# One transformer layer: causal attention, then a routed mixture of experts

A Trainium2 kernel in raw Bass, and a series of changes to it. Each change is traced through the code, then its result is given.

Each engine runs its own program in one Block: straight-line work for batch 0, a runtime loop over batches 1 to NB - 2 that takes two batches per trip, and straight-line work for the last batch. In the attention part PE makes scores, transposed probabilities, head outputs and projections in PSUM, ACT takes exponentials and copies banks out, the vector engine masks, divides, normalises and adds residuals into `x_sb`, and Pool computes reciprocal square roots with a power. Most float32 products are formed from a high and a low part of each operand. The expert part then routes the tokens of each batch, runs eight experts into `y_bank` and adds the result to `x_sb`, which Sync stores. All order between engines, and much of it within one engine, comes from semaphores, most with counts linear in the batch number.

## The inputs

The reference program's inputs, by name, type and shape:

~~~text
L0_attn_x: float32 [8, 512, 256]
L0_attn_W_K: float32 [16, 64, 256]
L0_attn_W_Q: float32 [16, 64, 256]
L0_attn_W_V: float32 [16, 64, 256]
L0_attn_W_O: float32 [256, 1024]
L0_ffn_gate_w: float32 [256, 8]
L0_ffn_w1: float32 [8, 256, 128]
L0_ffn_b1: float32 [8, 128]
L0_ffn_w2: float32 [8, 128, 256]
L0_ffn_b2: float32 [8, 256]
~~~

## The kernel

This version passes the check below. Parts that the changes do not touch are left out, as marked.

~~~python
from contextlib import ExitStack
import concourse.bass as bass
from concourse import mybir
ALU = mybir.AluOpType
ACT = mybir.ActivationFunctionType
AX = mybir.AxisListType
F32 = mybir.dt.float32
F32R = mybir.dt.float32r
P = 128
BANK = 512
NEG = 10000000000.0
EPS = 1e-5
EULER = 2.718281828459045
FLT_MAX = 3.4028234e38
def span(start, size):
    return bass.ds(start, size)
def wait(eng, sem, b, per_batch, k):
    if isinstance(b, int):
        if b * per_batch + k > 0:
            eng.wait_ge(sem, b * per_batch + k)
    else:
        eng.wait_ge(sem, b * per_batch + k)
def wait_alone(eng, sem, b, per_batch, k, passed):
    wait(eng, sem, b, per_batch, k)
    if not isinstance(b, int):
        eng.sem_inc(passed, 1)
def build_layer(nc, x, wq_t, wk_t, wv_t, wo_t, gate_w, w1, b1_t, w2, b2, out):
    NB, SEQ, D = x.shape
    F = wq_t.shape[1]
    NE, _, CAP = w1.shape
    DH = 64
    NH = F // DH
    NPAIR = NH // 2
    NT = SEQ // P
    NC = D // P
    NG = F // P
    HALF = NPAIR // 2
    SCALE = DH ** -0.5
    SW = P * NT * (NT + 1) // 2
    WSZ = NC * F
    assert SEQ == BANK and CAP == P and NC * F == NG * D == NE * NC * CAP == NE * D
    assert NT == 4 and NPAIR == 8 and NC == 2 and NB % 2 == 0 and NE == 8
    S_AT = [P * t * (t + 1) // 2 for t in range(NT)]
    PT_AT = {0: 0, 1: 512, 3: 896, 2: 1024}
    PT_UNITS = [((0,), 512), ((1, 3), 512), ((2,), 256)]
    SC_UNITS = [((3,), (0,)), ((2,), (0,)), ((1, 0), (0, 256))]
    AUX = 14
    K_V1, K_O1, K_XNT, K_V0, K_O0 = (0, 3, 4, 5), (1, 2), (6, 7), (8, 11, 12, 13), (9, 10)
    def aux_k(b, k):
        return 4 + k - (1 if isinstance(b, int) and b == NB - 1 and k > 8 else 0)
    aux_o1_last = AUX * (NB - 1) + aux_k(NB - 1, K_O0[1]) + 1
    aux_moe = aux_o1_last + 2
    with ExitStack() as ctx:
        def sb(name, shape, dt=F32):
            return ctx.enter_context(nc.sbuf_tensor(name, shape, dt))
        def bank(name):
            return ctx.enter_context(nc.psum_tensor(name, [P, BANK], F32))
        def sem(name):
            return ctx.enter_context(nc.semaphore(name))
# ... lines 60 to 97 left out
        def w_part(i, part):
            return w_split[:, (2 * i + part) * WSZ:(2 * i + part + 1) * WSZ]
# ... lines 100 to 177 left out
        XNT_SLOTS = [(3, 1), (4, 0)]
        V0_SLOTS = [(4, 1), (6, 0), (6, 1), (7, 0)]
        O0_SLOTS = [(5, 0), (5, 1)]
        STATS_SLOT, NORM_SLOT = (0, 0), (1, 0)
        MOE_STATS_SLOT = (4, 1)
        GATES_SLOT, W1_SLOT, W2_SLOT = (5, 0), (6, 0), (7, 0)
        LOGIT_SLOT, LOGIT_BACK_SLOT, SELECT_SLOT = (6, 0), (6, 1), (7, 1)
        def after(slot):
            p, ab = slot
            return (p, 1) if ab == 0 else (p + 1, 0)
        XNT_EXPERTS = [0, 2]
        LOGITS_AT, LOGIT_BACK_AT, SELT_AT = 3, 3, 7
        ROUTE_TAIL_AT = 6
        ROUTE = 12
        ROUTE_HEAD = 2
        def wait_z_used(eng, b, p):
            if p >= 0:
                wait(eng, aux_ready, b, AUX, aux_k(b, (K_O1 if p < HALF else K_O0)[1]) + 1)
            elif isinstance(b, int):
                wait(eng, aux_ready, b - 1, AUX, aux_k(b - 1, K_O0[1]) + 1)
            else:
                wait(eng, aux_ready, b, AUX, aux_k(b, K_O0[1]) + 1 - AUX)
        block = ctx.enter_context(nc.Block())
        def batches(eng, body):
            with eng.Fori(1, NB - 2, 2) as i:
                body(i, 1)
                body(i + 1, 0)
        def x_tiles(b, t, n):
            return x_sb[:, span(b * (NT * D) + t * D, n * D)]
        w_raw = [pt_sb[:, i % 2, :, 0:WSZ // 2] for i in range(2)]
        @block.sync
        def _(sp):
# ... lines 210 to 229 left out
            def duplicate(b, per, k, buf):
                wait_alone(sp, kq_lo, b, 2 * per, 2 * k + 1, passed)
                wait(sp, d_dup, b, 32 * per, 32 * k)
                for head, (src, dst) in enumerate(((0, 64), (64, 0))):
                    sp.dma_start(k_dup[dst:dst + 64, buf, head, :, :].bitcast(F32),
                                 k_dup[src:src + 64, buf, head, :, :].bitcast(F32)).then_inc(d_dup, 16)
            def batch(b, first_pair=1, last_pair=NPAIR):
                for p in range(first_pair, last_pair + 1):
                    duplicate(b, NPAIR, p, p % 2)
# ... lines 239 to 254 left out
            with sp.Fori(0, NB) as m:
                sp.wait_ge(res_ready, 2 * m + 2)
                sp.dma_start(out[span(m, 1)].rearrange("b (t p) d -> p (b t) d", p=P),
                             x_tiles(m, 0, NT).rearrange("p (t d) -> p t d", t=NT)).then_inc(d_out, 16)
            sp.wait_ge(d_out, 16 * NB)
        @block.gpsimd
        def _(pool):
            pool.memset(minus_half[:, :], -0.5).then_inc(const_set, 1)
            pool.memset(euler[:, :], EULER).then_inc(const_set, 1)
            pool.memset(ident[:, :], 0.0).then_inc(const_set, 1)
            pool.memset(mask[:, :], 0.0).then_inc(const_set, 1)
            pool.memset(before[:, :, :], 1.0).then_inc(const_set, 1)
            pool.memset(sel_pad[:, :, :], 0.0).then_inc(const_set, 1)
            pool.memset(gate_raw[:, :, :], 0.0).then_inc(const_set, 1)
            pool.wait_ge(const_set, 7)
            pool.affine_select(out=ident[:, :], in_=ident[:, :], compare_op=ALU.not_equal, fill=1.0,
                               base=0, pattern=[[-1, P]], channel_multiplier=1).then_inc(const_set, 1)
            pool.affine_select(out=mask[:, SEQ - P:SEQ], in_=mask[:, SEQ - P:SEQ], compare_op=ALU.is_ge,
                               fill=-NEG, base=0, pattern=[[-1, P]], channel_multiplier=1).then_inc(const_set, 1)
            pool.affine_select(out=before[:, :, :], in_=before[:, :, :], compare_op=ALU.is_ge, fill=0.0,
                               base=-1, pattern=[[1, NE], [-1, NE]], channel_multiplier=0).then_inc(const_set, 1)
            def rsqrt(c, k):
                wait_alone(pool, ln_step, c, 2, 2 * k + 2, passed)
                pool.tensor_scalar(var_eps[:, :], bn_mv[:, :, 1], EPS, None, ALU.add).then_inc(pool_step, 1)
                wait(pool, pool_step, c, 1, k + 1)
                pool.tensor_tensor(rstd[:, :], var_eps[:, :], minus_half[:, :], ALU.pow).then_inc(rstd_ready, 1)
            def rsqrt_moe(c, k):
                b = c + k
                wait_alone(pool, ln_moe_step, c, 2, 2 * k + 2, passed)
                pool.tensor_scalar(var_moe[:, :], mv_moe[:, :, 1], EPS, None, ALU.add)\
                    .then_inc(moe_pool_step, 1)
                wait(pool, moe_pool_step, c, 1, k + 1)
                pool.tensor_tensor(rstd_moe[:, span(b * NT, NT)], var_moe[:, :], minus_half[:, :], ALU.pow)\
                    .then_inc(rstd_moe_ready, 1)
            def route_exp_part(m, k):
                wait(pool, route_step, m, ROUTE, ROUTE * k + ROUTE_HEAD)
                pool.tensor_tensor(gate[:, :, :].rearrange("p t e -> p (t e)"), euler[:, :],
                                   logit[:, :, :].rearrange("p t e -> p (t e)"), ALU.pow).then_inc(route_exp, 1)
            def batch(b, q):
                rsqrt(b, 1)
                rsqrt_moe(b, -1)
            rsqrt(0, 0)
            rsqrt(0, 1)
            batches(pool, batch)
            pool.wait_ge(aux_ready, AUX * (NB - 1) + aux_k(NB - 1, K_XNT[1]) + 1)
            pool.memset(b2_raw, 0.0).then_inc(zero_set, 1)
            rsqrt_moe(NB - 1, -1)
            route_exp_part(0, 0)
            rsqrt_moe(NB, -1)
            route_exp_part(0, 1)
            batches(pool, lambda m, q: route_exp_part(m, 1))
        @block.scalar
        def _(act):
            def weight_hi(i, src, dst, landed, count, done):
                act.wait_ge(landed, count)
                act.activation(dst, src, ACT.Copy).then_inc(done, 1)
            def xnt_hi(b, per, k, u, buf):
                wait(act, aux_ready, b, per, k + 1)
                act.activation(xnT[:, buf, 0, u, :], aux_bank[:, :], ACT.Copy).then_inc(xn_hi, 1)
            def v_unit(b, k, half, t):
                wait(act, aux_ready, b, AUX, aux_k(b, k) + 1)
                act.activation(v_sb[:, t, half * SEQ:(half + 1) * SEQ], aux_bank[:, :], ACT.Copy)\
                   .then_inc(aux_free, 1)
            def k_hi(b, p, buf):
                wait(act, kq_ready, b, 2 * NPAIR, 2 * p + 1)
                wait(act, d_dup, b, 32 * NPAIR, 32 * (p - 1))
                for head in range(2):
                    r = slice(64 * head, 64 * head + 64)
                    last = act.activation(k_dup[r, buf, head, 0, :], kq_bank[r, :], ACT.Copy)
                last.then_inc(kq_hi, 1)
            def q_hi(b, p, buf):
                wait(act, kq_ready, b, 2 * NPAIR, 2 * p + 2)
                for head in range(2):
                    r = slice(64 * head, 64 * head + 64)
                    last = act.activation(q_stk[r, buf, head, :], kq_bank[r, :], ACT.Copy)
                last.then_inc(kq_hi, 1)
            def exps(b, h, order):
                for t in order:
                    wait(act, sc_masked, b, 4 * NH, 4 * h + NT - t)
                    s = s_sb[:, h % 2, S_AT[t]:S_AT[t] + P * (t + 1)]
                    act.activation(s, s, ACT.Exp, bias=neg_max[:, h % 2, t:t + 1], scale=-1.0,
                                   accum_out=row_sum[:, h % 2, t:t + 1]).then_inc(exp_done, 1)
            def pt_copy(b, h, unit):
                n = 3 * h + unit
                wait(act, pt_ready, b, 3 * NH, n + 1)
                tiles, width = PT_UNITS[unit]
                at = PT_AT[tiles[0]]
                pair = h // 2
                if unit == 0:
                    wait(act, z_ready, b, NPAIR, pair - 1)
                act.activation(pt_sb[:, pair % 2, h % 2, at:at + width], pt_bank[n % 2][:, 0:width], ACT.Copy)\
                   .then_inc(pt_copied, 1)
            def z_part(b, p):
                wait(act, z_ready, b, NPAIR, p + 1)
                wait_z_used(act, b, p)
                act.activation(zT[:, 0, p % HALF, :], z_bank[:, :], ACT.Copy).then_inc(z_hi, 1)
            def batch(b, q, first=False, last=False):
                for p in range(NPAIR):
                    for ab in range(2):
                        h = 2 * p + ab
                        slot = (p, ab)
                        if ab == 0 and not (first and p < 2):
                            z_part(b, p - 2)
                        if not (last and p == NPAIR - 1):
                            (k_hi if ab == 0 else q_hi)(b, p + 1, (p + 1) % 2)
                        for half, slots, ks in ((1, V1_SLOTS, K_V1), (0, V0_SLOTS, K_V0)):
                            for t in range(NT):
                                skip = (last and half == 0) or (first and half == 1 and t < 2)
# ... lines 363 to 377 left out
                        if last:
                            prepare_experts(slot)
            def prepare_experts(slot):
                if slot == GATES_SLOT:
                    weight_hi(2, gate_raw[:, :, :], gates_w[:, 0], d_small, 32, gates_hi)
# ... lines 383 to 385 left out
                    last.then_inc(pick_ready, 1)
                if slot == W1_SLOT:
                    weight_hi(0, w1_raw, w_part(0, 0).rearrange("p (a n) -> p a n", a=NT), d_w1, 16 * NT, moe_w_hi)
                    for buf in range(2):
                        act.activation(selT[buf].rearrange("p (a n) -> p a n", a=2),
                                       mask[:, 0:SEQ // 2].unsqueeze(1).broadcast_to([P, 2, SEQ // 2]), ACT.Copy)
                if slot == after(LOGIT_SLOT):
                    logitT_copy(0, 0, aux_bank)
                if slot == W2_SLOT:
                    weight_hi(1, w1_raw, w_part(1, 0).rearrange("p (a n) -> p a n", a=NT), d_w2, 16 * NT, moe_w_hi)
                    weight_hi(2, b2_raw, b2s[0], d_b2, 16 * NT, moe_w_hi)
            def logitT_copy(m, k, bank):
                wait(act, route_ready, m, 3, 3 * k + 1)
                act.activation(logitT, bank[0:32, :], ACT.Copy).then_inc(logitT_ready, 1)
            for i in range(2):
                weight_hi(i, w_raw[i % 2], w_part(i, 0).rearrange("p (c f) -> p c f", c=2), d_w[i], 16, w_hi)
# ... lines 402 to 418 left out
            def selT_copy(m, k, q):
                wait(act, route_ready, m, 3, 3 * k + 3)
                for t in range(NT):
                    act.activation(selT[q][32 * t:32 * t + 32, t * P:(t + 1) * P],
                                   route_bank[32 * t:32 * t + 32, 0:P], ACT.Copy).then_inc(selT_ready, 1)
            def experts(m, q, last=False):
                for e in range(NE):
                    wait(act, up_ready, m, NE, e + 1)
                    wait(act, h_sel_ready, m, NE, e - 1)
                    act.activation(h_sb[e % 2], up_bank[e % 2][:, :], ACT.Gelu, bias=b1_sb[:, e:e + 1])\
                       .then_inc(h_ready, 1)
                    wait(act, h_sel_ready, m, NE, e + 1)
                    wait(act, y_ready, m, NE, e - 1)
                    act.activation(h_hi[e % 2], h_sel[e % 2], ACT.Copy).then_inc(h_hi_ready, 1)
                    if not last and e in XNT_EXPERTS:
                        u = XNT_EXPERTS.index(e)
                        xnt_hi(m, 2, aux_moe + u, u, 1 - q)
                    if not last and e == LOGITS_AT:
                        logitT_copy(m, 1, route_bank)
                    if not last and e == SELT_AT:
                        selT_copy(m, 1, 1 - q)
# ... lines 440 to 443 left out
        @block.vector
        def _(dve):
            def weight_lo(src, hi, dst, ready, count, done):
                dve.wait_ge(ready, count)
                dve.tensor_tensor(dst, src, hi.bitcast(F32), ALU.subtract).then_inc(done, 1)
            def stats(c, k, b):
                for t in range(NT):
                    last = dve.bn_stats(bn_parts[:, t, :], x_tiles(b, t, 1))
                last.then_inc(ln_step, 1)
                wait_alone(dve, ln_step, c, 2, 2 * k + 1, passed)
                for t in range(NT):
                    last = dve.bn_aggr(bn_mv[:, t, :], bn_parts[:, t, :])
                last.then_inc(ln_step, 1)
            def stats_moe(c, k):
                b = c + k
                wait_alone(dve, rstd_moe_ready, c, 1, k, passed)
                for t in range(NT):
                    last = dve.bn_stats(bn_parts[:, t, :], x_tiles(b, t, 1))
                last.then_inc(ln_moe_step, 1)
                wait_alone(dve, ln_moe_step, c, 2, 2 * k + 1, passed)
                for t in range(NT):
                    last = dve.bn_aggr(mv_moe[:, t, :], bn_parts[:, t, :])
                last.then_inc(ln_moe_step, 1)
                wait(dve, ln_moe_step, c, 2, 2 * k + 2)
                dve.tensor_scalar(mean_moe[:, span(b * NT, NT)], mv_moe[:, :, 0], 1.0, None, ALU.mult)\
                   .then_inc(mean_moe_ready, 1)
            def normalise_moe(c, k, aux, ka):
                b = c + k
                wait(dve, rstd_moe_ready, c, 1, k + 1)
                wait(dve, aux_ready, *aux, ka)
                wait(dve, mean_moe_ready, c, 1, k + 1)
                dve.tensor_scalar(mean_now[:, :], mean_moe[:, span(b * NT, NT)], 1.0, None, ALU.mult)
                dve.tensor_scalar(rstd_now[:, :], rstd_moe[:, span(b * NT, NT)], 1.0, None, ALU.mult)\
                   .then_inc(norm_step, 1)
                wait(dve, norm_step, c, 1, k + 1)
# ... lines 479 to 482 left out
            def normalise(c, k, b, aux, ka):
                wait(dve, rstd_ready, c, 1, k + 1)
                wait(dve, aux_ready, *aux, ka)
                for t in range(NT):
                    last = dve.tensor_scalar(xn[:, t, :], x_tiles(b, t, 1), bn_mv[:, t, 0:1],
                                             rstd[:, t:t + 1], ALU.subtract, ALU.mult)
                last.then_inc(xn_ready, 1)
            def xnt_lo(c, k, u, buf):
                wait(dve, xn_hi, c, 2, 2 * k + u + 1)
                dve.tensor_tensor(xnT[:, buf, 1, u, :], aux_bank[:, :], xnT[:, buf, 0, u, :].bitcast(F32),
                                  ALU.subtract).then_inc(aux_free, 1)
            def k_lo(b, p, buf):
                wait(dve, kq_hi, b, 2 * NPAIR, 2 * p + 1)
                for head in range(2):
                    r = slice(64 * head, 64 * head + 64)
                    last = dve.tensor_tensor(k_dup[r, buf, head, 1, :], kq_bank[r, :],
                                             k_dup[r, buf, head, 0, :].bitcast(F32), ALU.subtract)
                last.then_inc(kq_lo, 1)
            def q_lo(b, p, buf):
                wait(dve, kq_hi, b, 2 * NPAIR, 2 * p + 2)
                for head in range(2):
                    r = slice(64 * head, 64 * head + 64)
                    o = slice(64 - 64 * head, 128 - 64 * head)
                    last = dve.tensor_tensor(q_stk[o, buf, head, :], kq_bank[r, :],
                                             q_stk[r, buf, head, :].bitcast(F32), ALU.subtract)
                last.then_inc(kq_lo, 1)
            def mask_and_max(b, h):
                wait(dve, pt_ready, b, 3 * NH, 3 * (h - 1))
                for unit, (tiles, cols) in enumerate(SC_UNITS):
                    wait_alone(dve, sc_ready, b, 3 * NH, 3 * h + unit + 1, passed)
                    for t, at in zip(tiles, cols):
                        n = P * (t + 1)
                        dve.tensor_tensor_reduce(
                            out=s_sb[:, h % 2, S_AT[t]:S_AT[t] + n], in0=sc_bank[unit][:, at:at + n],
                            in1=mask[:, SEQ - n:SEQ], scale=-SCALE, scalar=FLT_MAX, op0=ALU.add, op1=ALU.min,
                            accum_out=neg_max[:, h % 2, t:t + 1]).then_inc(sc_masked, 1)
            def divide(b, h):
                for i, (lo_t, hi_t) in enumerate(((2, 4), (0, 2))):
                    wait(dve, exp_done, b, 4 * NH, 4 * h + 2 * i + 2)
                    dve.reciprocal(row_inv[:, h % 2, lo_t:hi_t], row_sum[:, h % 2, lo_t:hi_t]).then_inc(inv_done, 1)
                    wait(dve, inv_done, b, 2 * NH, 2 * h + i + 1)
                    for t in (hi_t - 1, lo_t):
                        s = s_sb[:, h % 2, S_AT[t]:S_AT[t] + P * (t + 1)]
                        last = dve.tensor_scalar(s, s, row_inv[:, h % 2, t:t + 1], None, ALU.mult)
                    last.then_inc(p_ready, 1)
            def z_part(b, p):
                wait(dve, z_hi, b, NPAIR, p + 1)
                dve.tensor_tensor(zT[:, 1, p % HALF, :], z_bank[:, :], zT[:, 0, p % HALF, :].bitcast(F32),
                                  ALU.subtract).then_inc(z_lo, 1)
            def add_output(b, k, b_x, u):
                wait(dve, aux_ready, b, AUX, aux_k(b, k) + 1)
                dve.tensor_tensor(x_tiles(b_x, 2 * u, 2), x_tiles(b_x, 2 * u, 2), aux_bank[:, :], ALU.add)\
                   .then_inc(aux_free, 1)
            def linker(m, k, first):
                step = [first]
                def link(ins):
                    step[0] += 1
                    ins.then_inc(route_step, 1)
                    wait(dve, route_step, m, ROUTE, ROUTE * k + step[0])
                return link, step
            def route_head(m, k, bank):
                link, step = linker(m, k, 0)
                lg = bank[:, 0:P].rearrange("p (t e) -> p t e", t=NT)[:, :, 0:NE]
                tile_bc = [P, NT, NE]
                wait(dve, route_ready, m, 3, 3 * k + 2)
                link(dve.tensor_reduce(lmax[:, :], lg, AX.X, ALU.max))
                ins = dve.tensor_tensor(logit[:, :, :], lg, lmax[:, :].unsqueeze(2).broadcast_to(tile_bc), ALU.subtract)
                link(ins)
                assert step[0] == ROUTE_HEAD
            def route_tail(m, k, q):
# ... lines 553 to 568 left out
                link(dve.tensor_tensor(gate[:, :, :], gate[:, :, :], sel_pad[:, :, 0:NE], ALU.mult))
                link(dve.tensor_reduce(tok_w[:, q, :], gate[:, :, :], AX.X, ALU.add))
                assert step[0] == ROUTE
            def batch(b, q, first=False, last=False):
                for p in range(NPAIR):
                    for ab in range(2):
                        h = 2 * p + ab
                        slot = (p, ab)
                        for slots, ks, b_x in ((O1_SLOTS, K_O1, b - 1), (O0_SLOTS, K_O0, b)):
                            for u in range(2):
                                if slot == after(slots[u]) and not (first and slots == O1_SLOTS):
                                    add_output(b, ks[u], b_x, u)
                        mask_and_max(b, h)
                        if ab == 0 and not (first and p < 2):
                            z_part(b, p - 2)
                        for u in range(NC):
                            if slot == after(XNT_SLOTS[u]):
                                xnt_lo(b, 1, u, 1 - q)
                        if not (last and p == NPAIR - 1):
                            (k_lo if ab == 0 else q_lo)(b, p + 1, (p + 1) % 2)
                        divide(b, h)
                        if slot == STATS_SLOT and not last:
                            if first:
                                dve.wait_ge(d_x1, 16)
                            stats(b, 1, b + 1)
                        if slot == NORM_SLOT and not last:
                            normalise(b, 1, b + 1, (b, AUX), aux_k(0, K_XNT[1]) + 1 - AUX)
                            if first:
                                dve.wait_ge(d_x, 16 * (NB - 2))
                        if slot == NORM_SLOT and last:
                            normalise_moe(0, 0, (b, AUX), aux_k(0, K_XNT[1]) + 1 - AUX)
                        if slot == MOE_STATS_SLOT and not first:
                            stats_moe(b, -1)
                        if last:
                            prepare_experts(slot)
            def prepare_experts(slot):
                if slot == GATES_SLOT:
                    weight_lo(gate_raw[:, :, :], gates_w[:, 0], gates_w[:, 1], gates_hi, 1, gates_lo)
                if slot == W1_SLOT:
                    weight_lo(w1_raw, w_part(0, 0).rearrange("p (a n) -> p a n", a=NT),
                              w_part(0, 1).rearrange("p (a n) -> p a n", a=NT), moe_w_hi, 1, moe_w_lo)
                if slot == W2_SLOT:
                    route_head(0, 0, aux_bank)
                    weight_lo(w1_raw, w_part(1, 0).rearrange("p (a n) -> p a n", a=NT),
                              w_part(1, 1).rearrange("p (a n) -> p a n", a=NT), moe_w_hi, 2, moe_w_lo)
                    weight_lo(b2_raw, b2s[0], b2s[1], moe_w_hi, 3, moe_w_lo)
                if slot == SELECT_SLOT:
                    route_tail(0, 0, 0)
            dve.wait_ge(d_x0, 16)
# ... lines 618 to 625 left out
                      w_part(2, 1).rearrange("p (c f) -> p c f", c=2), w_hi, 3, w_lo)
            k_lo(0, 0, 0)
            q_lo(0, 0, 0)
            weight_lo(w_raw[1], w_part(3, 0).rearrange("p (c f) -> p c f", c=2),
                      w_part(3, 1).rearrange("p (c f) -> p c f", c=2), w_hi, 4, w_lo)
            dve.wait_ge(const_set, 10)
            batch(0, 0, first=True)
            batches(dve, lambda b, q: batch(b, q))
            batch(NB - 1, 1, last=True)
            z_part(NB, -2)
            z_part(NB, -1)
            for u in range(2):
                dve.wait_ge(aux_ready, aux_o1_last + u + 1)
                dve.tensor_tensor(x_tiles(NB - 1, 2 * u, 2), x_tiles(NB - 1, 2 * u, 2), aux_bank[:, :], ALU.add)\
                   .then_inc(aux_free, 1)
            dve.wait_ge(aux_free, aux_moe)
            stats_moe(NB, -1)
            def result(m, q, k=0):
                wait(dve, y_ready, m, NE, NE * (k + 1))
                for t in range(NT):
                    last = dve.scalar_tensor_tensor(
                        x_tiles(m + k, t, 1), y_bank[t // 2][:, (t % 2) * D:(t % 2) * D + D],
                        tok_w[:, q, t:t + 1], x_tiles(m + k, t, 1), ALU.mult, ALU.add)
                    if t % 2 == 1:
                        last.then_inc(res_ready, 1)
            def experts(m, q, first=False, last=False):
                if not last:
                    normalise_moe(m, 1, (m, 2), aux_moe)
                for e in range(NE):
                    wait(dve, h_ready, m, NE, e + 1)
                    wait(dve, mask_ready, m, NE, e + 1)
                    wait(dve, h_hi_ready, m, NE, e - 1)
                    dve.tensor_tensor(h_sel[e % 2], h_sb[e % 2], mask_bank[e % 2][:, :], ALU.mult)\
                       .then_inc(h_sel_ready, 1)
                    if not first and e == 0:
                        result(m, 1 - q, -1)
                    if not last and e == XNT_EXPERTS[0] + 1:
                        xnt_lo(m, NB + 1, 0, 1 - q)
                    if not last and e == XNT_EXPERTS[1] + 1:
                        xnt_lo(m, NB + 1, 1, 1 - q)
                    if not last and e == LOGIT_BACK_AT + 1:
                        route_head(m, 1, route_bank)
                    wait(dve, h_hi_ready, m, NE, e + 1)
                    dve.tensor_tensor(h_lo[e % 2], h_sel[e % 2], h_hi[e % 2].bitcast(F32), ALU.subtract)\
                       .then_inc(h_lo_ready, 1)
                    if not last and e == ROUTE_TAIL_AT:
                        route_tail(m, 1, 1 - q)
            experts(0, 0, first=True)
            batches(dve, lambda m, q: experts(m, q))
            experts(NB - 1, 1, last=True)
            result(NB - 1, 1)
        @block.tensor
        def _(pe):
            def split_product(out_ap, pairs):
                terms = [(s[i], v[j]) for s, v in pairs for i, j in ((0, 0), (0, 1), (1, 0))]
                for n, (s, v) in enumerate(terms):
                    last = pe.matmul(out_ap, s, v, start=(n == 0), stop=(n == len(terms) - 1))
                return last
            def k_or_q(b, p, w, unit, buf, cols):
                wait(pe, kq_lo, b, 2 * NPAIR, 2 * p + unit)
                split_product(kq_bank[:, :],
                              [([w[r][:, c, cols * P:(cols + 1) * P] for r in range(2)],
                                [xnT[:, buf, r, c, :] for r in range(2)]) for c in range(NC)]).then_inc(kq_ready, 1)
            def v_unit(b, k, half, t, buf):
                wait_aux(b, k)
                split_product(aux_bank[:, :],
                              [([xnT[:, buf, r, c, t * P:(t + 1) * P] for r in range(2)],
                                [wv[r][:, c, half * SEQ:(half + 1) * SEQ] for r in range(2)]) for c in range(NC)])\
                    .then_inc(aux_ready, 1)
            def wait_aux(b, k):
                wait(pe, aux_free, b, AUX, aux_k(b, k))
            def xnt_unit(u):
                for t in range(NT):
                    last = pe.transpose(aux_bank[:, t * P:(t + 1) * P], xn[:, t, u * P:(u + 1) * P], ident[:, :])
                last.then_inc(aux_ready, 1)
            def output_unit(u, half):
                for t in (2 * u, 2 * u + 1):
                    last = split_product(aux_bank[:, (t % 2) * D:(t % 2) * D + D],
                                         [([zT[:, r, g, t * P:(t + 1) * P] for r in range(2)],
                                           [wo[r][:, half * HALF + g, :] for r in range(2)]) for g in range(HALF)])
                last.then_inc(aux_ready, 1)
# ... lines 707 to 720 left out
            def transposes(b, h, units):
                wait(pe, p_ready, b, 2 * NH, 2 * (h + 1))
                for unit in units:
                    n = 3 * h + unit
                    wait(pe, pt_copied, b, 3 * NH, n - 1)
                    at = 0
                    for j in PT_UNITS[unit][0]:
                        for t in range(j, NT):
                            col = S_AT[t] + j * P
                            last = pe.transpose(pt_bank[n % 2][:, at:at + P], s_sb[:, h % 2, col:col + P], ident[:, :])
                            at += P
                    last.then_inc(pt_ready, 1)
            def head_outputs(b, p, keys):
                wait(pe, pt_copied, b, 3 * NH, 6 * p + 4 if keys[0] == 0 else 6 * p + 6)
                if keys[0] == 0:
                    wait(pe, z_lo, b, NPAIR, p)
                    if p == 0:
                        wait(pe, aux_free, b, AUX, 8 if isinstance(b, int) and b == 0 else 4)
                    if p == HALF:
                        wait_aux(b, K_V1[3] + 1)
                for j in keys:
                    for head in range(2):
                        n = SEQ - j * P
                        f = (2 * p + head) % NH * DH
                        last = pe.matmul(z_bank[64 * head:64 * head + 64, j * P:SEQ], v_sb[:, j, f:f + DH],
                                         pt_sb[:, p % 2, head, PT_AT[j]:PT_AT[j] + n],
                                         start=(j == 0), stop=(j == NT - 1))
                if keys[-1] == NT - 1:
                    last.then_inc(z_ready, 1)
            def logitT_unit(m, k, buf, bank):
                split_product(bank[0:32, :], [([gates_w[:, r, c, :] for r in range(2)],
                                               [xnT[:, buf, r, c, :] for r in range(2)])
                                              for c in range(NC)]).then_inc(route_ready, 1)
            def logit_unit(m, k, bank):
                wait_alone(pe, logitT_ready, m, 1, k + 1, passed)
                for t in range(NT):
                    last = pe.transpose(bank[:, 32 * t:32 * t + 32], logitT[:, t * P:(t + 1) * P], ident[0:32, 0:32])
                last.then_inc(route_ready, 1)
            def selT_unit(m, k):
                wait(pe, route_step, m, ROUTE, ROUTE * k + 10)
                pe.transpose(route_bank[:, 0:P], sel_pad[:, :, :].rearrange("p t e -> p (t e)"), ident[:, :])\
                  .then_inc(route_ready, 1)
            def up(m, e, q):
                wait(pe, h_ready, m, NE, e - 1)
                split_product(up_bank[e % 2][:, :],
                              [([w1s[r][:, e, c, :] for r in range(2)],
                                [xnT[:, q, r, c, :] for r in range(2)]) for c in range(NC)]).then_inc(up_ready, 1)
            def mask_unit(m, e, q):
                if e == 0:
                    wait(pe, selT_ready, m, NT, NT)
                wait(pe, h_sel_ready, m, NE, e - 1)
                pe.matmul(mask_bank[e % 2][:, :], pick[:, e:e + 1].broadcast_to([P, P]), selT[q],
                          start=True, stop=True).then_inc(mask_ready, 1)
            def down(m, e, q):
                wait(pe, h_lo_ready, m, NE, e + 1)
                for t in range(NT):
                    y = y_bank[t // 2][:, (t % 2) * D:(t % 2) * D + D]
                    if e == 0:
                        if t % 2 == 0:
                            wait(pe, res_ready, m, 2, t // 2 - 1)
                        for r in range(2):
                            pe.matmul(y, selT[q][:, t * P:(t + 1) * P], b2s[r], start=(t % 2 == 0 and r == 0), stop=False)
                    h = [h_hi[e % 2][:, t * P:(t + 1) * P], h_lo[e % 2][:, t * P:(t + 1) * P]]
                    for i, j in ((0, 0), (0, 1), (1, 0)):
                        last = pe.matmul(y, h[i], w2s[j][:, e % NE, :], start=False,
                                         stop=(e % NE == NE - 1 and t % 2 == 1 and i == 1))
                last.then_inc(y_ready, 1)
            def experts(m, q, first=False, last=False):
                for e in range(NE):
                    if not (first and e == 0):
                        up(m, e, q)
                    mask_unit(m, e, q)
                    if not last and e == LOGITS_AT:
                        wait(pe, aux_free, m, 2, aux_moe + 2)
                        logitT_unit(m, 1, 1 - q, route_bank)
                    if not (first and e == 0):
                        down(m, e - 1, q if e > 0 else 1 - q)
                    if not last and e == SELT_AT:
                        selT_unit(m, 1)
                    if not last and e == LOGIT_BACK_AT:
                        logit_unit(m, 1, route_bank)
                    if not last and e in XNT_EXPERTS:
                        u = XNT_EXPERTS.index(e)
                        wait(pe, xn_ready, m, 1, NB + 2)
                        wait(pe, aux_free, m, 2, aux_moe + u)
                        xnt_unit(u)
            def batch(b, q, first=False, last=False):
                for p in range(NPAIR):
                    for ab in range(2):
                        h = 2 * p + ab
                        slot = (p, ab)
                        scores(b, h)
                        if not (first and h == 0):
                            transposes(b, h - 1, (0, 1))
                        if ab == 1 and not (first and p == 0):
                            head_outputs(b, p - 1, (1, 2, 3))
                        for half, slots, ks in ((1, V1_SLOTS, K_V1), (0, V0_SLOTS, K_V0)):
                            for t in range(NT):
                                skip = (last and half == 0) or (first and half == 1 and t < 2)
                                if slot == slots[t] and not skip:
                                    v_unit(b, ks[t], half, t, 1 - q if half == 0 else q)
                        if not (first and h == 0):
                            transposes(b, h - 1, (2,))
                        if ab == 0 and not (first and p == 0):
                            head_outputs(b, p - 1, (0,))
                        for u in range(NC):
                            if slot == XNT_SLOTS[u]:
                                wait(pe, xn_ready, b, 1, 2)
                                wait_aux(b, K_XNT[u])
                                xnt_unit(u)
                        for half, slots, ks in ((1, O1_SLOTS, K_O1), (0, O0_SLOTS, K_O0)):
                            for u in range(2):
                                if slot == slots[u] and not (first and half == 1):
                                    wait(pe, z_lo, b, NPAIR, HALF * (1 - half))
                                    wait_aux(b, ks[u])
                                    output_unit(u, half)
                        if last and slot == LOGIT_SLOT:
                            pe.wait_ge(gates_lo, 1)
                            pe.wait_ge(aux_free, aux_o1_last)
                            logitT_unit(0, 0, 0, aux_bank)
                        if last and slot == LOGIT_BACK_SLOT:
                            logit_unit(0, 0, aux_bank)
                        pair = p + 1 + ab
                        if not (last and pair >= NPAIR):
                            k_or_q(b, pair, (wq, wk)[ab], 1 - ab, q if pair < NPAIR else 1 - q, pair % NPAIR)
            pe.wait_ge(const_set, 8)
            pe.wait_ge(xn_ready, 1)
            for u in range(NC):
                wait(pe, aux_free, 0, 0, u)
                xnt_unit(u)
            pe.wait_ge(aux_free, NC)
            pe.wait_ge(w_lo, 1)
            k_or_q(0, 0, wk, 0, 0, 0)
            pe.wait_ge(w_lo, 2)
            k_or_q(0, 0, wq, 1, 0, 0)
            k_or_q(0, 1, wk, 0, 0, 1)
# ... lines 857 to 874 left out
            for u in range(2):
                pe.wait_ge(z_lo, NPAIR * NB)
                pe.wait_ge(aux_free, aux_o1_last + u)
                output_unit(u, 1)
            experts(0, 0, first=True)
# ... lines 880 to 882 left out
def kernel(L0_attn_x, L0_attn_W_K, L0_attn_W_Q, L0_attn_W_V, L0_attn_W_O, L0_ffn_gate_w,
# ... lines 884 to 887 left out
    def rows(w):
        w = np.asarray(w)
        return np.ascontiguousarray(w.reshape(-1, w.shape[-1]).T)
# ... lines 891 to 901 left out
    }
    nc = bacc.Bacc("TRN2", target_bir_lowering=False, num_devices=1)
    args = {k: nc.dram_tensor(k, a.shape, mybir.dt.from_np(a.dtype), kind="ExternalInput").ap()
            for k, a in arrays.items()}
    y = nc.dram_tensor("y", arrays["x"].shape, F32, kind="ExternalOutput").ap()
# ... lines 907 to 910 left out
~~~

## The check

Each version is built for the chip and then run in the instruction-level simulator with its race detector on. The run must end, and the outputs must be finite and agree with the reference within bounds. A version can fail by a data race (a PSUM bank conflict among them), a semaphore race, a deadlock, NaN or inf, wrong values, a read of memory that it has not written, or a refusal by the build. The simulator fills memory that was never written with NaN and refuses most reads of bytes that still belong to an earlier tile.

## Change 1, to the kernel above

~~~diff
--- before.py
+++ after.py
@@ -456,7 +456,8 @@
                 last.then_inc(ln_step, 1)
             def stats_moe(c, k):
                 b = c + k
-                wait_alone(dve, rstd_moe_ready, c, 1, k, passed)
+                if isinstance(b, int):
+                    dve.wait_ge(rstd_moe_ready, b)
                 for t in range(NT):
                     last = dve.bn_stats(bn_parts[:, t, :], x_tiles(b, t, 1))
                 last.then_inc(ln_moe_step, 1)
~~~

In `stats_moe` the `wait_alone` on `rstd_moe_ready` becomes a plain `wait_ge` for an integer `b`, and calls from the runtime loop make no such wait. Two things are to be checked: whether Pool's read of `mv_moe` in `rsqrt_moe` is ordered before the next `bn_aggr` overwrites it inside the loop, and whether the count `b` matches what the straight-line calls need.

`rsqrt_moe` reads `mv_moe` in its `tensor_scalar`, which raises `moe_pool_step`, and Pool waits for that count before the power, so all later Pool work follows a finished read. In the loop Pool runs `rsqrt(b, 1)` and then `rsqrt_moe(b, -1)`. On the vector engine, `normalise` at slot (1, 0) of batch b + 1 waits for `rstd_ready` at b + 3. That increment belongs to `rsqrt(b + 1, 1)`, which lies behind `rsqrt_moe(b, -1)` on Pool. `stats_moe` follows at slot (4, 1), so its `bn_aggr` overwrites `mv_moe` after the read.

The last batch calls no `normalise`, so there the explicit wait carries the order. `stats_moe(NB - 1, -1)` has `b` = NB - 2. The loop makes one `rstd_moe_ready` increment for each of batches 1 to NB - 2, and the last of these follows the read in question. `stats_moe(NB, -1)` waits for NB - 1, the increment of `rsqrt_moe(NB - 1, -1)`. Both counts match the reader that must be finished, and each is reached without the work that waits for it.

Verdict: it passes the check.

Result: the version passed the check.

## Change 2, to the kernel above

~~~diff
--- before.py
+++ after.py
@@ -797,8 +797,9 @@
                         down(m, e - 1, q if e > 0 else 1 - q)
                     if not last and e == SELT_AT:
                         selT_unit(m, 1)
-                    if not last and e == LOGIT_BACK_AT:
-                        logit_unit(m, 1, route_bank)
+                    if not last and e == LOGITS_AT:
+                        wait(pe, aux_free, m, 2, aux_moe + 2)
+                        logitT_unit(m, 1, 1 - q, route_bank)
                     if not last and e in XNT_EXPERTS:
                         u = XNT_EXPERTS.index(e)
                         wait(pe, xn_ready, m, 1, NB + 2)
@@ -828,17 +829,20 @@
                                 wait(pe, xn_ready, b, 1, 2)
                                 wait_aux(b, K_XNT[u])
                                 xnt_unit(u)
+                        if last and slot == LOGIT_SLOT:
+                            pe.wait_ge(gates_lo, 1)
+                            wait_aux(b, K_V0[0])
+                            logitT_unit(0, 0, 0, aux_bank)
+                        if last and slot == O0_SLOTS[0]:
+                            pe.wait_ge(logitT_ready, 1)
                         for half, slots, ks in ((1, O1_SLOTS, K_O1), (0, O0_SLOTS, K_O0)):
                             for u in range(2):
                                 if slot == slots[u] and not (first and half == 1):
                                     wait(pe, z_lo, b, NPAIR, HALF * (1 - half))
                                     wait_aux(b, ks[u])
                                     output_unit(u, half)
-                        if last and slot == LOGIT_SLOT:
-                            pe.wait_ge(gates_lo, 1)
+                        if last and slot == LOGIT_BACK_SLOT:
                             pe.wait_ge(aux_free, aux_o1_last)
-                            logitT_unit(0, 0, 0, aux_bank)
-                        if last and slot == LOGIT_BACK_SLOT:
                             logit_unit(0, 0, aux_bank)
                         pair = p + 1 + ab
                         if not (last and pair >= NPAIR):
~~~

In the tensor engine's `experts`, a `logitT_unit` call after `down` replaces the `logit_unit` call; in the last batch `logitT_unit` waits by `wait_aux(b, K_V0[0])`, and a `logitT_ready` wait precedes the output unit at `O0_SLOTS[0]`. Two things are to be checked: whether `route_bank` holds transposed logits when `route_head` reads it, and whether that `logitT_ready` wait depends only on work issued before it.

`logitT_unit` writes `bank[0:32, :]`, with experts on partitions. The transposes in `logit_unit` put tokens there, as `route_head` reads them in `bank[:, 0:P]`. Expert step 3 keeps its `logitT_unit` before `down`, so that unit now runs twice and `logit_unit` not at all. The two increments bring `route_ready` to 3m + 5, and `route_head` would take untransposed logits. This fault lies in `experts`, which PE issues after the last attention batch.

In that batch PE reaches `O0_SLOTS[0]`, (5, 0), before `LOGIT_SLOT`, (6, 0). At (5, 0) it waits for `logitT_ready` 1 with the count at 0. The first increment is ACT's `logitT_copy(0, 0, aux_bank)` at (6, 1), which needs `route_ready` 1 from the `logitT_unit` at (6, 0), behind the wait.

ACT stops sooner still. At (5, 1), `q_hi(b, 6, 0)` needs `kq_ready` at 16b + 14. The `wq` product for pair 6 stands at the end of PE's slot (5, 0), so the count stays at 16b + 13. PE waits for ACT and ACT for PE: a deadlock.

Verdict: it deadlocks.

Result: the version deadlocked.

~~~text
DeadlockException: Deadlock detected!
simulate(): machine quiescent with 14 timeline(s) still parked — deadlock:
  Core 0: PE waits for ACT, ACT waits for PE.
  The program has branches, so an instruction said to be still to come may never run.
  Core 0: PE is stuck at I-9404 (EventSemaphore, just before kernel.py:682): logitT_ready (Sem146) is 0 and must be >= 1. ACT I-2434 (Activation, kernel.py:399) would add 1, but comes 36 instructions after I-2372, where ACT is stuck; 3 more instructions would add to it.
  Core 0: ACT is stuck at I-2372 (Activation, kernel.py:329): kq_ready (Sem124) is 125 and must be >= 126. PE I-9435 (Matmult, kernel.py:682) would add 1, but comes 30 instructions after I-9404, wh
~~~

## Change 3, to the kernel above

~~~diff
--- before.py
+++ after.py
@@ -456,7 +456,7 @@
                 last.then_inc(ln_step, 1)
             def stats_moe(c, k):
                 b = c + k
-                wait_alone(dve, rstd_moe_ready, c, 1, k, passed)
+                wait(dve, rstd_moe_ready, c, 1, k)
                 for t in range(NT):
                     last = dve.bn_stats(bn_parts[:, t, :], x_tiles(b, t, 1))
                 last.then_inc(ln_moe_step, 1)
~~~

In `stats_moe` the wait on `rstd_moe_ready` goes through `wait` instead of `wait_alone`, so loop calls no longer increment `passed` there. Two things are to be checked: whether the wait directly before `bn_stats` still keeps `mv_moe` from being overwritten until `rsqrt_moe` has read it, and whether nothing depends on the `passed` increments of this call.

`stats_moe(b, -1)` waits for `rstd_moe_ready` at b - 1, by `wait` just as by `wait_alone`. Pool raises that semaphore once per `rsqrt_moe`, starting with batch 1, so b - 1 is the power of `rsqrt_moe(b - 1, -1)`. Pool issues that power only after `moe_pool_step` shows its `tensor_scalar`, the reader of `mv_moe`, complete. On the vector engine the wait precedes the four `bn_stats`, and the last of them raises `ln_moe_step` to 2b - 1. `bn_aggr`, the writer of `mv_moe`, waits for that 2b - 1. The chain runs from Pool's read through the wait and the `bn_stats` to the overwrite without a gap.

`passed` receives its adds in `wait_alone`, after the wait has succeeded and only for a runtime batch. The straight-line calls `stats_moe(NB - 1, -1)` and `stats_moe(NB, -1)` never made one. Sync, Pool, PE and the vector engine share the semaphore, so its total does not identify this call. The data handed over here is counted by `rstd_moe_ready`, `ln_moe_step` and `mean_moe_ready`, and all three keep their increments.

Verdict: it passes the check.

Result: the version passed the check.
